# A change to a kernel

A Trainium2 kernel in raw Bass. Each change is traced through the code before it is run; then its result is given, and at the end why.

## The inputs

From the reference program:

~~~python
kernel_name = 'mk_gnn_preln_d1_gnn_r64_0878eb'
_drawn_inputs = setup_inputs
def setup_inputs(seed: int=0):
    np.random.seed(seed)
    _w = jnp.asarray
    def _rec_inputs():
        import jax
        import jax.numpy as jnp
        _gk = jax.random.key(seed)
        x = -0.000202 + 1 * jax.random.normal(jax.random.fold_in(_gk, 1), (100000, 64), jnp.float32)
        src = jax.random.randint(jax.random.fold_in(_gk, 2), (25000,), 0, 100000, jnp.int32)
        dst = jax.random.randint(jax.random.fold_in(_gk, 3), (25000,), 0, 100000, jnp.int32)
        _o = jnp.argsort(dst, stable=True)
        src = src[_o]
        dst = dst[_o]
        edge_attr_32 = 0.000189758 + 1.00013 * jax.random.normal(jax.random.fold_in(_gk, 11), (25000, 32), jnp.float32)
        return (x, src, dst, edge_attr_32)
    x, src, dst, edge_attr_32 = _rec_inputs()
    def _L0_gnn_setup():
        import jax, jax.numpy as jnp
        import numpy as np
        N_NODES = 100000
        N_EDGES = 25000
        NODE_F = 64
        EDGE_F = 32
        BN_EPS = 1e-05
        key = jax.random.key(seed)
        ks = jax.random.split(key, 8)
        in_dim = 2 * NODE_F + EDGE_F
        scale = 1.0 / np.sqrt(in_dim)
        return {'node_attrs': jax.random.normal(ks[0], (N_NODES, NODE_F), jnp.float32), 'edge_index': jax.random.randint(ks[1], (2, N_EDGES), 0, N_NODES, jnp.int64), 'edge_attrs': jax.random.normal(ks[2], (N_EDGES, EDGE_F), jnp.float32), 'W_f': jax.random.normal(ks[3], (in_dim, NODE_F), jnp.float32) * scale, 'b_f': jnp.zeros((NODE_F,), jnp.float32), 'W_s': jax.random.normal(ks[4], (in_dim, NODE_F), jnp.float32) * scale, 'b_s': jnp.zeros((NODE_F,), jnp.float32), 'gamma': jnp.ones((NODE_F,), jnp.float32), 'beta': jnp.zeros((NODE_F,), jnp.float32)}
    _L0_gnn_all = _L0_gnn_setup()
    _L0_gnn_in = {k: v for k, v in _L0_gnn_all.items() if k in ('W_f', 'b_f', 'W_s', 'b_s', 'gamma', 'beta')}
    del _L0_gnn_all
    return {'x': x, 'src': src, 'dst': dst, 'edge_attr_32': edge_attr_32, 'L0_gnn_W_f': _L0_gnn_in['W_f'], 'L0_gnn_b_f': _L0_gnn_in['b_f'], 'L0_gnn_W_s': _L0_gnn_in['W_s'], 'L0_gnn_b_s': _L0_gnn_in['b_s'], 'L0_gnn_gamma': _L0_gnn_in['gamma'], 'L0_gnn_beta': _L0_gnn_in['beta']}
def setup_inputs(seed=0):
    import zlib
    import numpy as np
    out = dict(_drawn_inputs(seed))
    spreads = {'L0_gnn_b_f': (0.0, 0.8),
     'L0_gnn_b_s': (0.0, 0.8),
     'L0_gnn_gamma': (1.0, 0.2),
     'L0_gnn_beta': (0.0, 0.1)}
    factors = {}
    for name, (base, spread) in spreads.items():
        noise = np.random.default_rng([zlib.crc32(name.encode()), seed]).standard_normal(out[name].shape)
        drawn = base * np.exp(spread * noise) if base else spread * noise
        out[name] = jnp.asarray(drawn.astype(out[name].dtype))
    for name, factor in factors.items():
        out[name] = (out[name] * factor).astype(out[name].dtype)
    return out
~~~

## The kernel

This version passes the check below. Parts that the changes do not touch are left out, as marked.

~~~python
from contextlib import ExitStack
import concourse.bass as bass
from concourse import mybir
F32 = mybir.dt.float32
BF16 = mybir.dt.bfloat16
I32 = mybir.dt.int32
ALU = mybir.AluOpType
ACT = mybir.ActivationFunctionType
AX = mybir.AxisListType
P = 128
NODES, EDGES, F, EF = 100000, 25000, 64, 32
EPS = 1e-5
TILES = 4
GATHERED = 2 * TILES
BULK = 16
ROWS = GATHERED + BULK
E_COLS = EDGES // P
E_REST = EDGES - P * E_COLS
ALL_TILES = E_COLS + 1
GROUPS = ALL_TILES // TILES
LAST = GROUPS - 1
N_ROWS = NODES // P
N_REST = NODES - P * N_ROWS
LAST_ROWS = N_ROWS - BULK * LAST
UNROLL = 6
ITERS = LAST // UNROLL
SKEW = 4
STEPS = GROUPS + SKEW
SLOTS = 3
G_SLOTS = 6
SPILL = 19
KEPT_ROWS = (GROUPS - SPILL) * BULK
ACC_FIRST = 8
CATCH_UP = (24, 32, 40)
ZERO_PARTS = 16
ZERO_EARLY = 5
DUMP = (TILES + 1) * P
# ... lines 38 to 40 left out
S_BLK = 32
K_BLK = 32
BLOCKS = [(r, min(S_BLK, SPILL * BULK - r)) for r in range(0, SPILL * BULK, S_BLK)]
SPILLED_BLOCKS = len(BLOCKS)
BLOCKS += [(r, min(K_BLK, N_ROWS - r)) for r in range(SPILL * BULK, N_ROWS, K_BLK)]
NB = len(BLOCKS)
M_BUFS = 9
SQ_ROWS = 20
SQ_BANKS = (4, 5, 6)
Y_ROWS = 32
BANK_ROWS = 8
PSUM_BANKS = 8
Y_FIRST = 4
Y_BLOCK = 12
Y_AHEAD = 3
WHOLE_SHIFTS = 4
TAIL_ROWS = 13
TAIL_SQ = 5
SPLIT = 3
class Group:
    def __init__(self, it, off):
        self.it, self.off = it, off
    def back(self, n):
        return Group(self.it, self.off - n)
    @property
    def known(self):
        return isinstance(self.it, int)
    @property
    def n(self):
        return self.it * UNROLL + self.off
    def slot(self, ring):
        return self.off % ring
    def uses(self, ring):
        return self.it * (UNROLL // ring) + self.off // ring
    def exists(self):
        return not self.known or 0 <= self.n < GROUPS
    def nodes(self):
        return not self.known or SKEW <= self.n < STEPS
    @property
    def first_row(self):
        return 0 if self.exists() else GATHERED
    @property
    def end_row(self):
        return ROWS if self.nodes() else GATHERED
def wait_group(eng, sem, g, per=1):
    if not g.known or g.n >= 0:
        eng.wait_ge(sem, per * (g.n + 1) if per > 1 else g.n + 1)
def in_steps(g):
    return not g.known or 0 <= g.n < STEPS
def run_groups(eng, step, extra):
    for u in range(UNROLL):
        step(Group(0, u))
    with eng.Fori(1, ITERS) as it:
        for u in range(UNROLL):
            step(Group(it, u))
    for u in range(GROUPS - LAST + extra):
        step(Group(ITERS, u))
def build(nc, x, src, dst, ea, w_f, b_f, w_s, b_s, gamma, beta, out, msgs, y_spill):
    x_rows = x[0:P * N_ROWS, :].rearrange("(p r) f -> p r f", p=P)
    ea_tiles = ea[0:P * E_COLS, :].rearrange("(p t) f -> p t f", p=P)
    m_rows = msgs[0:P * N_ROWS, :].rearrange("(p r) f -> p r f", p=P)
    out_rows = out[0:P * N_ROWS, :].rearrange("(p r) f -> p r f", p=P)
    with ExitStack() as outer:
        def sem(name):
            return outer.enter_context(nc.semaphore(name))
        def keep(name, shape, dt=F32):
            return outer.enter_context(nc.sbuf_tensor(name, shape, dt))
        y_kept = keep("y_kept", [P, KEPT_ROWS, F])
        ones = keep("ones", [P, P])
        ident = keep("ident", [P, P])
        eps_col = keep("eps_col", [P, 1])
# ... lines 112 to 117 left out
def stage_one(nc, sem, x, src, dst, ea, w_f, b_f, w_s, b_s, msgs, y_spill,
              x_rows, ea_tiles, m_rows, y_kept, ones, ident, eps_col, one_col, msg_sum):
    with ExitStack() as ctx:
        def sb(name, shape, dt=F32):
            return ctx.enter_context(nc.sbuf_tensor(name, shape, dt))
        def ps(name, shape):
            return ctx.enter_context(nc.psum_tensor(name, shape, F32))
# ... lines 125 to 222 left out
        X_LAST, EA_LAST = 2, 3
# ... lines 224 to 267 left out
            def load(g):
                if g.nodes():
                    load_nodes(g)
                if g.exists():
                    load_edges(g)
# ... lines 273 to 302 left out
        def _(pool):
            pool.sem_inc(slots_free, UNROLL - 1)
            pool.memset(ident[:, :], 0.0).then_inc(masks_set, 1)
            pool.memset(upto[:, :], 1.0).then_inc(masks_set, 1)
            pool.wait_ge(masks_set, 2)
            pool.affine_select(out=ident[:, :], in_=ident[:, :], compare_op=ALU.not_equal, fill=1.0,
                               base=0, pattern=[[-1, P]], channel_multiplier=1).then_inc(masks_made, 1)
            pool.affine_select(out=upto[:, :], in_=upto[:, :], compare_op=ALU.is_ge, fill=0.0,
                               base=0, pattern=[[-1, P]], channel_multiplier=1).then_inc(masks_made, 1)
            def gather(n, tiles):
                if n >= G_SLOTS:
                    pool.wait_ge(centred, n - G_SLOTS + 1)
                for j in tiles:
                    for c in range(2):
                        pool.indirect_dma_start(
                            xg[:, n % G_SLOTS, 2 * j + c, :], None, x,
                            bass.IndirectOffsetOnAxis(ap=ids[:, c, n * TILES + j:n * TILES + j + 1], axis=0),
                        ).then_inc(gathered[n % G_SLOTS], 16)
            def accumulate(n):
                pool.wait_ge(comb_copied, n + 1)
                pool.wait_ge(target_done, n + 1)
                if n:
                    pool.wait_ge(accumulated, 16 * TILES * n)
                pool.sem_inc(slots_free, 1)
                for j in range(TILES):
                    pool.indirect_dma_start(
                        msgs, bass.IndirectOffsetOnAxis(ap=target[:, n % UNROLL, j:j + 1], axis=0),
                        comb[:, n % UNROLL, j, :], None, compute_op=ALU.add,
                    ).then_inc(accumulated, 16)
            pool.wait_ge(ids_main, 32)
            behind = 0
            for n in range(GROUPS):
                if n == LAST:
                    pool.wait_ge(ids_rest, 64)
                gather(n, range(0, TILES // 2))
                if n in CATCH_UP:
                    accumulate(behind)
                    behind += 1
                gather(n, range(TILES // 2, TILES))
                if n == ACC_FIRST:
                    pool.wait_ge(table_zeroed, 16 * (ZERO_PARTS + 2))
                if n >= ACC_FIRST:
                    accumulate(behind)
                    behind += 1
            for n in range(behind, GROUPS):
                accumulate(n)
            pool.wait_ge(accumulated, 16 * ALL_TILES)
# ... lines 350 to 383 left out
            def stage_sources(g):
                wait_group(dve, target_done, g.back(UNROLL))
                dve.tensor_copy(own_b[:, g.slot(UNROLL), :, :], src_b[:, :, bass.ds(g.n * TILES, TILES)])
                dve.tensor_copy(own[:, g.slot(UNROLL), :],
                                src_f[:, bass.ds(g.n * TILES, TILES)]).then_inc(own_staged, 1)
            def less_mean(g, rows, x_of):
                n = rows.stop - rows.start
                return dve.scalar_tensor_tensor(
                    out=xc[:, g.slot(2), rows, :], in0=row_sum[:, rows].unsqueeze(2).to_broadcast([P, n, F]),
                    scalar=-1.0 / F, in1=x_of, op0=ALU.mult, op1=ALU.add)
# ... lines 394 to 404 left out
            def centre_edges(g):
                slot, rows = g.slot(G_SLOTS), slice(0, GATHERED)
                dve.wait_ge(gathered[slot], 16 * GATHERED * g.uses(G_SLOTS) + 16 * GATHERED)
                wait_group(dve, centred, g.back(1))
                dve.tensor_reduce(row_sum[:, rows], xg[:, slot, :, :], AX.X, ALU.add).then_inc(edges_summed, 1)
                wait_group(dve, edges_summed, g)
                wait_group(dve, z_turned, g.back(2))
                less_mean(g, rows, xg[:, slot, :, :]).then_inc(centred, 1)
            def sum_squares(g):
                wait_group(dve, squared, g)
                wait_group(dve, lnv_done, g.back(1))
                rows = slice(g.first_row, g.end_row)
                dve.tensor_reduce(row_ssq[:, rows], sq[:, rows, :], AX.X, ALU.add).then_inc(ssq_done, 1)
            def count_not_later(g, b):
                if b == 0:
                    wait_group(dve, src_spread, g)
                    wait_group(dve, later_done, g.back(1))
                ins = dve.scalar_tensor_tensor(
                    out=not_later[:, b, :], in0=ps_src[:, b, :], scalar=own[:, g.slot(UNROLL), b:b + 1],
                    in1=upto[:, :], op0=ALU.is_equal, op1=ALU.mult, accum_out=no_later[:, b:b + 1])
                if b == TILES - 1:
                    ins.then_inc(not_later_done, 1)
# ... lines 427 to 441 left out
            def softplus(g):
                wait_group(dve, spl_done, g)
                wait_group(dve, msg_done, g.back(1))
                wait_group(dve, gate_done, g.back(1))
                dve.scalar_tensor_tensor(out=soft[:, :, :], in0=ps_v[g.slot(2)][:, :, :], scalar=0.0, in1=spl[:, :, :],
                                         op0=ALU.max, op1=ALU.add).then_inc(soft_done, 1)
            def normalise(g):
                wait_group(dve, rstd_done, g)
                rows = slice(g.first_row, g.end_row)
                h = xc[:, g.slot(2), rows, :]
                dve.scalar_tensor_tensor(out=h, in0=h, scalar=0.0,
                                         in1=row_rstd[:, rows].unsqueeze(2)
                                         .to_broadcast([P, g.end_row - g.first_row, F]),
                                         op0=ALU.max, op1=ALU.mult).then_inc(h_done, 1)
# ... lines 456 to 472 left out
            def message(g):
                wait_group(dve, gate_done, g)
                wait_group(dve, comb_done, g.back(1))
                dve.tensor_tensor(msg[:, :, :], gate[:, :, :], soft[:, :, F:2 * F], ALU.mult).then_inc(msg_done, 1)
# ... lines 477 to 547 left out
            def square(g):
                wait_group(act, centred, g)
                wait_group(act, ssq_done, g.back(1))
                rows = slice(g.first_row, g.end_row)
                act.activation(sq[:, rows, :], xc[:, g.slot(2), rows, :], ACT.Square).then_inc(squared, 1)
            def rstd(g):
                wait_group(act, ssq_done, g)
                wait_group(act, rstd_done, g.back(1))
                rows = slice(g.first_row, g.end_row)
                act.activation(row_lnv[:, rows], row_ssq[:, rows], ACT.Ln, bias=eps_col[:, 0:1],
                               scale=1.0 / F).then_inc(lnv_done, 1)
                wait_group(act, lnv_done, g)
                wait_group(act, h_done, g.back(1))
                act.activation(row_rstd[:, rows], row_lnv[:, rows], ACT.Exp, scale=-0.5).then_inc(rstd_done, 1)
            def gates(g):
                wait_group(act, soft_done, g)
                wait_group(act, msg_done, g.back(1))
                act.activation(gate[:, :, :], soft[:, :, 0:F], ACT.Exp, scale=-1.0).then_inc(gate_done, 1)
            def copy_turned(g):
                wait_group(act, ea_turned, g)
                wait_group(act, v_done, g.back(1))
                act.activation(ea_t[:, :], ps_e, ACT.Copy).then_inc(ea_copied, 1)
                wait_group(act, z_turned, g)
                act.activation(z_t[:, :, :], ps_z[:, :, :], ACT.Copy).then_inc(z_copied, 1)
            def softplus_log(g):
                wait_group(act, v_done, g)
                wait_group(act, soft_done, g.back(1))
                act.activation(spl[:, :, :], ps_v[g.slot(2)][:, :, :], ACT.Abs).then_inc(spl_steps, 1)
                act.wait_ge(spl_steps, 2 * g.n + 1)
                act.activation(spl[:, :, :], spl[:, :, :], ACT.Exp, scale=-1.0).then_inc(spl_steps, 1)
                act.wait_ge(spl_steps, 2 * g.n + 2)
                act.activation(spl[:, :, :], spl[:, :, :], ACT.Ln, bias=one_col[:, 0:1]).then_inc(spl_done, 1)
# ... lines 580 to 592 left out
            def copy_comb(g):
                wait_group(act, comb_done, g)
                wait_group(act, slots_free, g)
                act.activation(comb[:, g.slot(UNROLL), :, :], ps_c, ACT.Copy).then_inc(comb_copied, 1)
            def spill(g):
                wait_group(act, y_done, g)
                row = (g.n - SKEW) * BULK
                act.dma_start(y_spill[:, bass.ds(row, BULK), :],
                              y_kept[:, bass.ds(row, BULK), :]).then_inc(spilled, 16)
# ... lines 602 to 637 left out
            def turn_edges(g):
                extra = 16 * (EA_LAST - 1) if g.known and g.n == LAST else 0
                pe.wait_ge(ea_loaded[g.slot(SLOTS)], 16 * g.uses(SLOTS) + 16 + extra)
                wait_group(pe, ea_copied, g.back(1))
                wait_group(pe, comb_copied, g.back(2))
                pe.transpose(ps_e, eas[:, g.slot(SLOTS), :, :].rearrange("p t f -> p (t f)"),
                             ident[:, :]).then_inc(ea_turned, 1)
# ... lines 645 to 653 left out
            def turn_z(g):
                wait_group(pe, h_done, g)
                wait_group(pe, z_copied, g.back(1))
                for j in range(TILES):
                    ins = pe.transpose(ps_z[:, j, :],
                                       xc[:, g.slot(2), 2 * j:2 * j + 2, :].rearrange("p c f -> p (c f)"),
                                       ident[:, :])
                ins.then_inc(z_turned, 1)
# ... lines 662 to 688 left out
            def step(g):
                if g.back(3).exists():
                    combine(g.back(3))
                if g.back(1).exists():
                    turn_z(g.back(1))
                    turn_edges(g.back(1))
                    products(g.back(1))
                    spread_sources(g.back(1))
            run_groups(pe, step, 3)
def stage_two(nc, sem, msgs, y_spill, gamma, beta, out, m_rows, out_rows, y_kept, ones, ident, eps_col, msg_sum):
    with ExitStack() as ctx:
        def sb(name, shape, dt=F32):
            return ctx.enter_context(nc.sbuf_tensor(name, shape, dt))
        m_buf = sb("m_buf", [P, M_BUFS, max(n for _, n in BLOCKS), F])
        m_rest = sb("m_rest", [N_REST, F])
        sq_acc = sb("sq_acc", [P, BANK_ROWS, F])
        sq_row = sb("sq_row", [P, F])
        gam = sb("gam", [P, F])
        bet = sb("bet", [P, F])
        mean = sb("mean", [P, F])
        mean2 = sb("mean2", [P, F])
        var = sb("var", [P, F])
        lnv = sb("lnv", [P, F])
        scale = sb("scale", [P, F])
        shift = sb("shift", [P, F])
        part = sb("part", [P, SPLIT, F], BF16)
        left = sb("left", [P, SPLIT, F])
        own_part = sb("own_part", [P, SPLIT, F], BF16)
        shift_row = sb("shift_row", [P, F], BF16)
        ones_b = sb("ones_b", [SPLIT, P], BF16)
        gram_diag = sb("gram_diag", [P, 2, F])
        sq_tail = sb("sq_tail", [P, F])
        blank = sb("blank", [SPLIT, BANK_ROWS, F], BF16)
        ps_all = ctx.enter_context(nc.psum_tensor("ps_all", [P, 2 * Y_ROWS, F], F32))
        ps_sq = [ps_all[:, i * BANK_ROWS:(i + 1) * BANK_ROWS, :] for i in SQ_BANKS]
        last_bank = (PSUM_BANKS - 1) * BANK_ROWS
        ps_gram = ps_all[:, last_bank:last_bank + 2, :].rearrange("p r f -> p (r f)")
        ps_tot = ps_all[:, last_bank + 2, :]
        m_loaded = [sem(f"m_loaded{i}") for i in range(M_BUFS)]
        tail_loaded = sem("tail_loaded")
        rest_loaded = sem("rest_loaded")
        affine_loaded = sem("affine_loaded")
        y_loaded = [sem(f"y_loaded{i}") for i in range(SPILLED_BLOCKS)]
        rows_squared = sem("rows_squared")
        acc_cleared = sem("acc_cleared")
        rows_added = sem("rows_added")
        acc_reduced = sem("acc_reduced")
        tail_reduced = sem("tail_reduced")
        blank_set = sem("blank_set")
        banks_blank = sem("banks_blank")
        block_crossed = sem("block_crossed")
        diag_taken = sem("diag_taken")
        total_ready = sem("total_ready")
        var_ready = sem("var_ready")
        ln_ready = sem("ln_ready")
        rstd_ready = sem("rstd_ready")
        chain = sem("chain")
        shift_ready = sem("shift_ready")
        split_steps = sem("split_steps")
        split_done = sem("split_done")
        scaled = sem("scaled")
        y_copied = sem("y_copied")
        y_summed = sem("y_summed")
        added = sem("added")
        rest_done = sem("rest_done")
        stored = [sem(f"stored{i}") for i in range(M_BUFS)]
        rest_stored = sem("rest_stored")
        tail_at = BLOCKS[-1][1] - TAIL_ROWS
        def pieces(b):
            n = BLOCKS[b][1]
            if b == NB - 1:
                return [(0, tail_at, BANK_ROWS), (tail_at, TAIL_ROWS, TAIL_SQ)]
            return [(0, n, n * SQ_ROWS // S_BLK)]
        chunks = [(b, r, min(BANK_ROWS, r0 + q - r)) for b in range(NB) for r0, _, q in pieces(b)
                  for r in range(r0, r0 + q, BANK_ROWS)]
        def chunks_of(b):
            return len([c for c in chunks if c[0] <= b])
        held = list(range(NB - M_BUFS, NB))
        order = held + list(range(SPILLED_BLOCKS, NB - M_BUFS)) + list(range(SPILLED_BLOCKS))
        assert len(order) == NB
        rest_row = (LAST - SPILL) * BULK + LAST_ROWS
        def buf_of(i):
            return order[i] % M_BUFS if i < M_BUFS else order[i % M_BUFS] % M_BUFS
        def loads_of(i):
            b = buf_of(i)
            return len([k for k in range(NB) if k % M_BUFS == b]) + len(
                [k for k in range(M_BUFS, i + 1) if buf_of(k) == b])
        def stores_of(i):
            return len([k for k, _, _ in y_parts if k <= i and buf_of(k) == buf_of(i)])
        def y_of(b):
            n = BLOCKS[b][1]
            r0 = BLOCKS[b if b >= SPILLED_BLOCKS else order[takes[b]]][0] - SPILL * BULK
            return y_kept[:, r0:r0 + n, :]
# ... lines 782 to 785 left out
        y_loads = sorted(takes, key=lambda b: takes[b])
        def part_rows(i):
            return {0: BANK_ROWS, 1: Y_ROWS // 2, NB - 2: BANK_ROWS, NB - 1: BANK_ROWS}.get(i, Y_ROWS)
        y_parts = [(i, r, min(part_rows(i), BLOCKS[b][1] - r)) for i, b in enumerate(order)
                   for r in range(0, BLOCKS[b][1], part_rows(i))]
        def sums_of(i):
            return len([k for k, _, _ in y_parts if k <= i])
        bank_of = []
        for _, _, n in y_parts:
            bank_of.append(sum((m + BANK_ROWS - 1) // BANK_ROWS for _, _, m in y_parts[:len(bank_of)]) % PSUM_BANKS)
            assert bank_of[-1] * BANK_ROWS + n <= PSUM_BANKS * BANK_ROWS
        def banks(k):
            return set(range(bank_of[k], bank_of[k] + (y_parts[k][2] + BANK_ROWS - 1) // BANK_ROWS))
        def ps_y(k):
            return ps_all[:, bank_of[k] * BANK_ROWS:bank_of[k] * BANK_ROWS + y_parts[k][2], :]
        def held_by(k):
            return max([j + 1 for j in range(k) if banks(j) & banks(k)], default=0)
        block = ctx.enter_context(nc.Block())
        @block.sync
        def _(sp):
            for b, (r0, _) in enumerate(BLOCKS):
                if b >= M_BUFS:
                    sp.wait_ge(rows_squared, chunks_of(b - M_BUFS))
                    sp.wait_ge(block_crossed, b - M_BUFS + 1)
                for r, n, _ in pieces(b):
                    sp.dma_start(m_buf[:, b % M_BUFS, r:r + n, :], m_rows[:, r0 + r:r0 + r + n, :]
                                 ).then_inc(tail_loaded if r else m_loaded[b % M_BUFS], 16)
            def load_y(b):
                r0, n = BLOCKS[b]
                sp.wait_ge(y_copied, sums_of(takes[b]))
                sp.dma_start(y_of(b), y_spill[:, r0:r0 + n, :]).then_inc(y_loaded[b], 16)
            for b in y_loads[:Y_AHEAD]:
                load_y(b)
            for i in range(M_BUFS, NB):
                r0, n = BLOCKS[order[i]]
                sp.wait_ge(stored[buf_of(i)], 16 * stores_of(i - M_BUFS))
                sp.dma_start(m_buf[:, buf_of(i), 0:n, :], m_rows[:, r0:r0 + n, :]).then_inc(m_loaded[buf_of(i)], 16)
                for b in y_loads[Y_AHEAD + i - M_BUFS:Y_AHEAD + i - M_BUFS + 1]:
                    load_y(b)
        @block.scalar
        def _(act):
            act.dma_start(m_rest[:, :], msgs[P * N_ROWS:NODES, :]).then_inc(rest_loaded, 16)
            for to, row in ((gam, gamma), (bet, beta)):
                act.dma_start(to[:, :], row.rearrange("(a f) -> a f", a=1).to_broadcast([P, F])
                              ).then_inc(affine_loaded, 16)
            def copy_y(k):
                i, r, n = y_parts[k]
                if order[i] < SPILLED_BLOCKS:
                    act.wait_ge(y_loaded[order[i]], 16)
                act.activation(ps_y(k), y_of(order[i])[:, r:r + n, :], ACT.Copy).then_inc(y_copied, 1)
            act.wait_ge(banks_blank, 1)
            for k, (b, r, n) in enumerate(chunks):
                if k >= len(ps_sq):
                    act.wait_ge(rows_added, k - len(ps_sq) + 1)
                act.wait_ge(m_loaded[b % M_BUFS], 16 * (b // M_BUFS + 1))
                if b == NB - 1 and r >= tail_at:
                    act.wait_ge(tail_loaded, 16)
                act.activation(ps_sq[k % len(ps_sq)][:, 0:n, :], m_buf[:, b % M_BUFS, r:r + n, :], ACT.Square
                               ).then_inc(rows_squared, 1)
                if k + 1 == chunks_of(b) and Y_BLOCK <= b < Y_BLOCK + Y_FIRST:
                    copy_y(b - Y_BLOCK)
            act.wait_ge(var_ready, 1)
            act.activation(lnv[:, :], var[:, :], ACT.Ln, bias=eps_col[:, 0:1]).then_inc(ln_ready, 1)
            act.wait_ge(ln_ready, 1)
            act.activation(var[:, :], lnv[:, :], ACT.Exp, scale=-0.5).then_inc(rstd_ready, 1)
            copied = Y_FIRST
            for k in range(-1, len(y_parts)):
                if k >= 0:
                    i, r, n = y_parts[k]
                    r0 = BLOCKS[order[i]][0] + r
                    act.wait_ge(added, k + 1)
                    act.dma_start(out_rows[:, r0:r0 + n, :], m_buf[:, buf_of(i), r:r + n, :]
                                  ).then_inc(stored[buf_of(i)], 16)
                while copied < len(y_parts) and held_by(copied) <= k + 1:
                    if max(banks(copied)) == PSUM_BANKS - 1 and not held_by(copied):
                        act.wait_ge(banks_blank, 2)
                    copy_y(copied)
                    copied += 1
            act.wait_ge(rest_done, 3)
            act.dma_start(out[P * N_ROWS:NODES, :], m_rest[:, :]).then_inc(rest_stored, 16)
            for k in range(M_BUFS):
                last = max(i for i in range(NB) if buf_of(i) == k)
                act.wait_ge(stored[k], 16 * stores_of(last))
            act.wait_ge(rest_stored, 16)
        @block.tensor
        def _(pe):
            def clear(bank):
                return pe.matmul(ps_all[:, bank * BANK_ROWS:(bank + 1) * BANK_ROWS, :], ones_b[:, :], blank[:, :, :],
                                 start=True, stop=True, skip_group_check=True)
            def add_shift(k):
                _, _, n = y_parts[k]
                pe.wait_ge(y_copied, k + 1)
                for c in range(0, n, BANK_ROWS):
                    w = min(BANK_ROWS, n - c)
                    if k < WHOLE_SHIFTS:
                        ins = pe.matmul(ps_y(k)[:, c:c + w, :], ones[0:1, :],
                                        shift[0:1, :].unsqueeze(1).to_broadcast([1, w, F]),
                                        start=False, stop=True, skip_group_check=True)
                    else:
                        ins = pe.matmul(ps_y(k)[:, c:c + w, :], ones_b[:, :],
                                        shift_row[0:SPLIT, :].unsqueeze(1).to_broadcast([SPLIT, w, F]),
                                        start=False, stop=True, skip_group_check=True)
                ins.then_inc(y_summed, 1)
            def cross(rows, w, start):
                return pe.matmul(ps_gram[0:w, 0:w], rows, rows, start=start, stop=True, skip_group_check=True)
            pe.wait_ge(blank_set, 1)
            for bank in range(PSUM_BANKS - 1):
                ins = clear(bank)
            ins.then_inc(banks_blank, 1)
            begun = False
            for b in range(NB):
                pe.wait_ge(m_loaded[b % M_BUFS], 16 * (b // M_BUFS + 1))
                for r0, n, q in pieces(b):
                    if r0:
                        pe.wait_ge(tail_loaded, 16)
                    for r in range(r0 + q, r0 + n, 2):
                        w = min(2, r0 + n - r)
                        ins = cross(m_buf[:, b % M_BUFS, r:r + w, :].rearrange("p r f -> p (r f)"), w * F, not begun)
                        begun = True
                ins.then_inc(block_crossed, 1)
                if b == M_BUFS:
                    pe.wait_ge(rest_loaded, 16)
                    cross(m_rest[:, :], F, False)
            pe.wait_ge(acc_reduced, 1)
            pe.wait_ge(tail_reduced, 1)
            pe.wait_ge(diag_taken, 1)
            pe.matmul(ps_tot, ones[:, :], sq_row[:, :], start=True, stop=False)
            pe.matmul(ps_tot, ones[:, :], sq_tail[:, :], start=False, stop=False)
            for c in range(2):
                ins = pe.matmul(ps_tot, ones[:, :], gram_diag[:, c, :], start=False, stop=(c == 1))
            ins.then_inc(total_ready, 1)
            pe.wait_ge(var_ready, 1)
            clear(PSUM_BANKS - 1).then_inc(banks_blank, 1)
            pe.wait_ge(shift_ready, 1)
            for k in range(len(y_parts)):
                if k == WHOLE_SHIFTS:
                    pe.wait_ge(split_done, 1)
                add_shift(k)
        @block.gpsimd
        def _(pool):
            pool.wait_ge(shift_ready, 1)
            for k in range(SPLIT):
                pool.tensor_copy(part[:, k, :], shift[:, :] if k == 0 else left[:, k, :]).then_inc(split_steps, 1)
                pool.wait_ge(split_steps, 1 + 2 * k)
                if k < SPLIT - 1:
                    pool.tensor_tensor(left[:, k + 1, :], shift[:, :] if k == 0 else left[:, k, :], part[:, k, :],
                                       ALU.subtract).then_inc(split_steps, 1)
                    pool.wait_ge(split_steps, 2 + 2 * k)
            for k in range(SPLIT):
                pool.tensor_scalar(own_part[:, k, :], part[:, k, :], ident[:, k:k + 1], None, ALU.mult
                                   ).then_inc(split_steps, 1)
            pool.wait_ge(split_steps, 3 * SPLIT - 1)
            pool.tensor_tensor(own_part[:, 0, :], own_part[:, 0, :], own_part[:, 1, :], ALU.add).then_inc(split_steps, 1)
            pool.wait_ge(split_steps, 3 * SPLIT)
            pool.tensor_tensor(shift_row[:, :], own_part[:, 0, :], own_part[:, 2, :], ALU.add).then_inc(split_done, 1)
        @block.vector
        def _(dve):
            dve.memset(blank[:, :, :], 0.0)
            dve.memset(ones_b[:, :], 1.0).then_inc(blank_set, 1)
            dve.memset(sq_acc[:, :, :], 0.0).then_inc(acc_cleared, 1)
            dve.tensor_scalar(mean[:, :], msg_sum[:, :], 1.0 / NODES, None, ALU.mult).then_inc(chain, 1)
            dve.wait_ge(chain, 1)
            dve.tensor_tensor(mean2[:, :], mean[:, :], mean[:, :], ALU.mult).then_inc(chain, 1)
            dve.wait_ge(acc_cleared, 1)
            last = len(chunks) - 1
            for k, (_, _, n) in enumerate(chunks[:last]):
                dve.wait_ge(rows_squared, k + 1)
                if k:
                    dve.wait_ge(rows_added, k)
                dve.tensor_tensor(sq_acc[:, 0:n, :], sq_acc[:, 0:n, :], ps_sq[k % len(ps_sq)][:, 0:n, :],
                                  ALU.add).then_inc(rows_added, 1)
            dve.wait_ge(rows_added, last)
            dve.tensor_reduce(sq_row[:, :], sq_acc[:, :, :].rearrange("p r f -> p f r"), AX.X,
                              ALU.add).then_inc(acc_reduced, 1)
            dve.wait_ge(rows_squared, last + 1)
            n = chunks[last][2]
            dve.tensor_reduce(sq_tail[:, :], ps_sq[last % len(ps_sq)][:, 0:n, :].rearrange("p r f -> p f r"), AX.X,
                              ALU.add).then_inc(tail_reduced, 1)
            dve.wait_ge(block_crossed, NB)
            dve.tensor_tensor(gram_diag[:, :, :].rearrange("p r f -> p (r f)"), ps_gram, ident[:, :],
                              ALU.mult).then_inc(diag_taken, 1)
            dve.wait_ge(chain, 2)
            dve.wait_ge(total_ready, 1)
            dve.scalar_tensor_tensor(out=var[:, :], in0=ps_tot, scalar=1.0 / NODES, in1=mean2[:, :],
                                     op0=ALU.mult, op1=ALU.subtract).then_inc(var_ready, 1)
            dve.wait_ge(rstd_ready, 1)
            dve.wait_ge(affine_loaded, 32)
            dve.tensor_tensor(scale[:, :], var[:, :], gam[:, :], ALU.mult).then_inc(chain, 1)
            dve.wait_ge(chain, 3)
            dve.tensor_tensor(mean2[:, :], mean[:, :], scale[:, :], ALU.mult).then_inc(chain, 1)
            dve.wait_ge(chain, 4)
            dve.tensor_tensor(shift[:, :], bet[:, :], mean2[:, :], ALU.subtract).then_inc(shift_ready, 1)
            for k, (i, r, n) in enumerate(y_parts):
                m = m_buf[:, buf_of(i), r:r + n, :]
                dve.wait_ge(m_loaded[buf_of(i)], 16 * loads_of(i))
                dve.tensor_tensor(m, m, scale[:, :].unsqueeze(1).to_broadcast([P, n, F]), ALU.mult).then_inc(scaled, 1)
                dve.wait_ge(scaled, k + 1)
                dve.wait_ge(y_summed, k + 1)
                dve.tensor_tensor(m, m, ps_y(k), ALU.add).then_inc(added, 1)
            dve.tensor_tensor(m_rest[:, :], m_rest[:, :], scale[0:N_REST, :], ALU.mult).then_inc(rest_done, 1)
            dve.wait_ge(rest_done, 1)
            dve.tensor_tensor(m_rest[:, :], m_rest[:, :], y_kept[0:N_REST, rest_row, :], ALU.add).then_inc(rest_done, 1)
            dve.wait_ge(rest_done, 2)
            dve.tensor_tensor(m_rest[:, :], m_rest[:, :], shift[0:N_REST, :], ALU.add).then_inc(rest_done, 1)
_INS = ["x", "src", "dst", "edge_attr_32", "L0_gnn_W_f", "L0_gnn_b_f", "L0_gnn_W_s", "L0_gnn_b_s",
        "L0_gnn_gamma", "L0_gnn_beta"]
def kernel(**inputs):
# ... lines 993 to 997 left out
    for name in _INS:
        a = _np.ascontiguousarray(inputs[name])
        arrays[f"in_{name}_dram"] = a
        args.append(nc.dram_tensor(f"in_{name}_dram", a.shape, mybir.dt.from_np(a.dtype), kind="ExternalInput").ap())
    out = nc.dram_tensor("out_dram", (NODES, F), F32, kind="ExternalOutput").ap()
    msgs = nc.dram_tensor("msgs_dram", (NODES + DUMP, F), F32, kind="Internal").ap()
    y_spill = nc.dram_tensor("y_spill_dram", (P, SPILL * BULK, F), F32, kind="Internal").ap()
# ... lines 1005 to 1008 left out
~~~

## The check

Each version is built for the chip and then run in the instruction-level simulator with its race detector on. The run must end, and the outputs must be finite and agree with the reference within bounds. A version can fail by a data race, a semaphore race, a deadlock, NaN or inf, wrong values, a read of memory that it has not written, or a refusal by the build. The simulator fills memory that was never written with NaN and refuses most reads of bytes that still belong to an earlier tile. The race detector takes semaphore waits and drains, with what follows from them, as order. Queue order serves between TensorE's matmuls and transposes, except in the row-tile case below; on another engine it does not order a compute instruction's write after an earlier compute instruction's read, whatever the distance. It also counts as data races, when nothing orders them, two engines on one PSUM bank and 32-partition quadrant, reads included; two matmuls from different row tiles of one tiling mode into one bank and quadrant; and two Pool instructions in which different Q7 cores both read or both write the same 16 partitions, the cores being counted from each operand's start partition. A wait on an engine's compute instruction covers its earlier compute instructions. Most reads of SBUF or PSUM bytes last written under another tensor's name are refused, padding included.

## Change 1, to the kernel above

~~~diff
--- before.py
+++ after.py
@@ -53,9 +53,8 @@
 Y_FIRST = 4
 Y_BLOCK = 12
 Y_AHEAD = 3
-WHOLE_SHIFTS = 4
-TAIL_ROWS = 13
-TAIL_SQ = 5
+BETA_PARTS = Y_FIRST
+LAST_PIECES = ((0, 16, 8), (16, 8, 0), (24, 5, 5))
 SPLIT = 3
 class Group:
     def __init__(self, it, off):
@@ -700,6 +699,7 @@
         def sb(name, shape, dt=F32):
             return ctx.enter_context(nc.sbuf_tensor(name, shape, dt))
         m_buf = sb("m_buf", [P, M_BUFS, max(n for _, n in BLOCKS), F])
+        m_last = sb("m_last", [P, BLOCKS[-1][1], F])
         m_rest = sb("m_rest", [N_REST, F])
         sq_acc = sb("sq_acc", [P, BANK_ROWS, F])
         sq_row = sb("sq_row", [P, F])
@@ -708,24 +708,23 @@
         mean = sb("mean", [P, F])
         mean2 = sb("mean2", [P, F])
         var = sb("var", [P, F])
-        lnv = sb("lnv", [P, F])
         scale = sb("scale", [P, F])
         shift = sb("shift", [P, F])
         part = sb("part", [P, SPLIT, F], BF16)
-        left = sb("left", [P, SPLIT, F])
+        left = sq_acc[:, 0:SPLIT, :]
         own_part = sb("own_part", [P, SPLIT, F], BF16)
         shift_row = sb("shift_row", [P, F], BF16)
         ones_b = sb("ones_b", [SPLIT, P], BF16)
         gram_diag = sb("gram_diag", [P, 2, F])
         sq_tail = sb("sq_tail", [P, F])
-        blank = sb("blank", [SPLIT, BANK_ROWS, F], BF16)
+        blank = sb("blank", [SPLIT, F], BF16)
         ps_all = ctx.enter_context(nc.psum_tensor("ps_all", [P, 2 * Y_ROWS, F], F32))
         ps_sq = [ps_all[:, i * BANK_ROWS:(i + 1) * BANK_ROWS, :] for i in SQ_BANKS]
         last_bank = (PSUM_BANKS - 1) * BANK_ROWS
         ps_gram = ps_all[:, last_bank:last_bank + 2, :].rearrange("p r f -> p (r f)")
         ps_tot = ps_all[:, last_bank + 2, :]
         m_loaded = [sem(f"m_loaded{i}") for i in range(M_BUFS)]
-        tail_loaded = sem("tail_loaded")
+        last_loaded = [sem(f"last_loaded{i}") for i in range(len(LAST_PIECES))]
         rest_loaded = sem("rest_loaded")
         affine_loaded = sem("affine_loaded")
         y_loaded = [sem(f"y_loaded{i}") for i in range(SPILLED_BLOCKS)]
@@ -740,39 +739,55 @@
         diag_taken = sem("diag_taken")
         total_ready = sem("total_ready")
         var_ready = sem("var_ready")
-        ln_ready = sem("ln_ready")
         rstd_ready = sem("rstd_ready")
         chain = sem("chain")
         shift_ready = sem("shift_ready")
         split_steps = sem("split_steps")
         split_done = sem("split_done")
+        mean_taken = sem("mean_taken")
+        scale_ready = sem("scale_ready")
         scaled = sem("scaled")
         y_copied = sem("y_copied")
         y_summed = sem("y_summed")
         added = sem("added")
         rest_done = sem("rest_done")
-        stored = [sem(f"stored{i}") for i in range(M_BUFS)]
+        stored = [sem(f"stored{i}") for i in range(M_BUFS + 1)]
         rest_stored = sem("rest_stored")
-        tail_at = BLOCKS[-1][1] - TAIL_ROWS
+        assert sum(n for _, n, _ in LAST_PIECES) == BLOCKS[-1][1]
         def pieces(b):
             n = BLOCKS[b][1]
             if b == NB - 1:
-                return [(0, tail_at, BANK_ROWS), (tail_at, TAIL_ROWS, TAIL_SQ)]
+                return list(LAST_PIECES)
             return [(0, n, n * SQ_ROWS // S_BLK)]
-        chunks = [(b, r, min(BANK_ROWS, r0 + q - r)) for b in range(NB) for r0, _, q in pieces(b)
+        def wait_piece(eng, b, j):
+            if b == NB - 1:
+                eng.wait_ge(last_loaded[j], 16)
+            else:
+                eng.wait_ge(m_loaded[b % M_BUFS], 16 * (b // M_BUFS + 1))
+        def m_scan(b, r, n):
+            return m_last[:, r:r + n, :] if b == NB - 1 else m_buf[:, b % M_BUFS, r:r + n, :]
+        chunks = [(b, r, min(BANK_ROWS, r0 + q - r), j) for b in range(NB) for j, (r0, _, q) in enumerate(pieces(b))
                   for r in range(r0, r0 + q, BANK_ROWS)]
         def chunks_of(b):
             return len([c for c in chunks if c[0] <= b])
-        held = list(range(NB - M_BUFS, NB))
-        order = held + list(range(SPILLED_BLOCKS, NB - M_BUFS)) + list(range(SPILLED_BLOCKS))
+        held = list(range(NB - 1 - M_BUFS, NB - 1))
+        order = held + [NB - 1] + list(range(SPILLED_BLOCKS, NB - 1 - M_BUFS)) + list(range(SPILLED_BLOCKS))
         assert len(order) == NB
         rest_row = (LAST - SPILL) * BULK + LAST_ROWS
+        in_ring = [i for i in range(NB) if order[i] != NB - 1]
         def buf_of(i):
-            return order[i] % M_BUFS if i < M_BUFS else order[i % M_BUFS] % M_BUFS
-        def loads_of(i):
-            b = buf_of(i)
-            return len([k for k in range(NB) if k % M_BUFS == b]) + len(
-                [k for k in range(M_BUFS, i + 1) if buf_of(k) == b])
+            return M_BUFS if order[i] == NB - 1 else held[in_ring.index(i) % M_BUFS] % M_BUFS
+        def m_out(i, r, n):
+            return m_last[:, r:r + n, :] if order[i] == NB - 1 else m_buf[:, buf_of(i), r:r + n, :]
+        def wait_m(eng, i):
+            if order[i] == NB - 1:
+                for loaded in last_loaded:
+                    eng.wait_ge(loaded, 16)
+            else:
+                b = buf_of(i)
+                loads = len([k for k in range(NB - 1) if k % M_BUFS == b]) + len(
+                    [k for k in in_ring[M_BUFS:] if k <= i and buf_of(k) == b])
+                eng.wait_ge(m_loaded[b], 16 * loads)
         def stores_of(i):
             return len([k for k, _, _ in y_parts if k <= i and buf_of(k) == buf_of(i)])
         def y_of(b):
@@ -804,23 +819,23 @@
         @block.sync
         def _(sp):
             for b, (r0, _) in enumerate(BLOCKS):
-                if b >= M_BUFS:
+                if M_BUFS <= b < NB - 1:
                     sp.wait_ge(rows_squared, chunks_of(b - M_BUFS))
                     sp.wait_ge(block_crossed, b - M_BUFS + 1)
-                for r, n, _ in pieces(b):
-                    sp.dma_start(m_buf[:, b % M_BUFS, r:r + n, :], m_rows[:, r0 + r:r0 + r + n, :]
-                                 ).then_inc(tail_loaded if r else m_loaded[b % M_BUFS], 16)
+                for j, (r, n, _) in enumerate(pieces(b)):
+                    sp.dma_start(m_scan(b, r, n), m_rows[:, r0 + r:r0 + r + n, :]
+                                 ).then_inc(last_loaded[j] if b == NB - 1 else m_loaded[b % M_BUFS], 16)
             def load_y(b):
                 r0, n = BLOCKS[b]
                 sp.wait_ge(y_copied, sums_of(takes[b]))
                 sp.dma_start(y_of(b), y_spill[:, r0:r0 + n, :]).then_inc(y_loaded[b], 16)
             for b in y_loads[:Y_AHEAD]:
                 load_y(b)
-            for i in range(M_BUFS, NB):
+            for k, i in enumerate(in_ring[M_BUFS:]):
                 r0, n = BLOCKS[order[i]]
-                sp.wait_ge(stored[buf_of(i)], 16 * stores_of(i - M_BUFS))
+                sp.wait_ge(stored[buf_of(i)], 16 * stores_of(in_ring[k]))
                 sp.dma_start(m_buf[:, buf_of(i), 0:n, :], m_rows[:, r0:r0 + n, :]).then_inc(m_loaded[buf_of(i)], 16)
-                for b in y_loads[Y_AHEAD + i - M_BUFS:Y_AHEAD + i - M_BUFS + 1]:
+                for b in y_loads[Y_AHEAD + k:Y_AHEAD + k + 1]:
                     load_y(b)
         @block.scalar
         def _(act):
@@ -834,28 +849,20 @@
                     act.wait_ge(y_loaded[order[i]], 16)
                 act.activation(ps_y(k), y_of(order[i])[:, r:r + n, :], ACT.Copy).then_inc(y_copied, 1)
             act.wait_ge(banks_blank, 1)
-            for k, (b, r, n) in enumerate(chunks):
+            for k, (b, r, n, j) in enumerate(chunks):
                 if k >= len(ps_sq):
                     act.wait_ge(rows_added, k - len(ps_sq) + 1)
-                act.wait_ge(m_loaded[b % M_BUFS], 16 * (b // M_BUFS + 1))
-                if b == NB - 1 and r >= tail_at:
-                    act.wait_ge(tail_loaded, 16)
-                act.activation(ps_sq[k % len(ps_sq)][:, 0:n, :], m_buf[:, b % M_BUFS, r:r + n, :], ACT.Square
-                               ).then_inc(rows_squared, 1)
+                wait_piece(act, b, j)
+                act.activation(ps_sq[k % len(ps_sq)][:, 0:n, :], m_scan(b, r, n), ACT.Square).then_inc(rows_squared, 1)
                 if k + 1 == chunks_of(b) and Y_BLOCK <= b < Y_BLOCK + Y_FIRST:
                     copy_y(b - Y_BLOCK)
-            act.wait_ge(var_ready, 1)
-            act.activation(lnv[:, :], var[:, :], ACT.Ln, bias=eps_col[:, 0:1]).then_inc(ln_ready, 1)
-            act.wait_ge(ln_ready, 1)
-            act.activation(var[:, :], lnv[:, :], ACT.Exp, scale=-0.5).then_inc(rstd_ready, 1)
             copied = Y_FIRST
             for k in range(-1, len(y_parts)):
                 if k >= 0:
                     i, r, n = y_parts[k]
                     r0 = BLOCKS[order[i]][0] + r
                     act.wait_ge(added, k + 1)
-                    act.dma_start(out_rows[:, r0:r0 + n, :], m_buf[:, buf_of(i), r:r + n, :]
-                                  ).then_inc(stored[buf_of(i)], 16)
+                    act.dma_start(out_rows[:, r0:r0 + n, :], m_out(i, r, n)).then_inc(stored[buf_of(i)], 16)
                 while copied < len(y_parts) and held_by(copied) <= k + 1:
                     if max(banks(copied)) == PSUM_BANKS - 1 and not held_by(copied):
                         act.wait_ge(banks_blank, 2)
@@ -863,28 +870,23 @@
                     copied += 1
             act.wait_ge(rest_done, 3)
             act.dma_start(out[P * N_ROWS:NODES, :], m_rest[:, :]).then_inc(rest_stored, 16)
-            for k in range(M_BUFS):
+            for k in range(M_BUFS + 1):
                 last = max(i for i in range(NB) if buf_of(i) == k)
                 act.wait_ge(stored[k], 16 * stores_of(last))
             act.wait_ge(rest_stored, 16)
         @block.tensor
         def _(pe):
             def clear(bank):
-                return pe.matmul(ps_all[:, bank * BANK_ROWS:(bank + 1) * BANK_ROWS, :], ones_b[:, :], blank[:, :, :],
+                return pe.matmul(ps_all[:, bank * BANK_ROWS:(bank + 1) * BANK_ROWS, :], ones_b[:, :],
+                                 blank[:, :].unsqueeze(1).to_broadcast([SPLIT, BANK_ROWS, F]),
                                  start=True, stop=True, skip_group_check=True)
-            def add_shift(k):
+            def add_row(k, weights, row):
                 _, _, n = y_parts[k]
                 pe.wait_ge(y_copied, k + 1)
                 for c in range(0, n, BANK_ROWS):
                     w = min(BANK_ROWS, n - c)
-                    if k < WHOLE_SHIFTS:
-                        ins = pe.matmul(ps_y(k)[:, c:c + w, :], ones[0:1, :],
-                                        shift[0:1, :].unsqueeze(1).to_broadcast([1, w, F]),
-                                        start=False, stop=True, skip_group_check=True)
-                    else:
-                        ins = pe.matmul(ps_y(k)[:, c:c + w, :], ones_b[:, :],
-                                        shift_row[0:SPLIT, :].unsqueeze(1).to_broadcast([SPLIT, w, F]),
-                                        start=False, stop=True, skip_group_check=True)
+                    ins = pe.matmul(ps_y(k)[:, c:c + w, :], weights, row.unsqueeze(1).to_broadcast([row.shape[0], w, F]),
+                                    start=False, stop=True, skip_group_check=True)
                 ins.then_inc(y_summed, 1)
             def cross(rows, w, start):
                 return pe.matmul(ps_gram[0:w, 0:w], rows, rows, start=start, stop=True, skip_group_check=True)
@@ -894,33 +896,32 @@
             ins.then_inc(banks_blank, 1)
             begun = False
             for b in range(NB):
-                pe.wait_ge(m_loaded[b % M_BUFS], 16 * (b // M_BUFS + 1))
-                for r0, n, q in pieces(b):
-                    if r0:
-                        pe.wait_ge(tail_loaded, 16)
+                for j, (r0, n, q) in enumerate(pieces(b)):
+                    if q < n:
+                        wait_piece(pe, b, j)
                     for r in range(r0 + q, r0 + n, 2):
                         w = min(2, r0 + n - r)
-                        ins = cross(m_buf[:, b % M_BUFS, r:r + w, :].rearrange("p r f -> p (r f)"), w * F, not begun)
+                        ins = cross(m_scan(b, r, w).rearrange("p r f -> p (r f)"), w * F, not begun)
                         begun = True
                 ins.then_inc(block_crossed, 1)
+                if Y_BLOCK < b <= Y_BLOCK + BETA_PARTS:
+                    pe.wait_ge(affine_loaded, 32)
+                    add_row(b - Y_BLOCK - 1, ones[0:1, :], bet[0:1, :])
                 if b == M_BUFS:
                     pe.wait_ge(rest_loaded, 16)
                     cross(m_rest[:, :], F, False)
             pe.wait_ge(acc_reduced, 1)
+            pe.matmul(ps_tot, ones[:, :], sq_row[:, :], start=True, stop=False)
+            pe.wait_ge(diag_taken, 1)
+            for c in range(2):
+                pe.matmul(ps_tot, ones[:, :], gram_diag[:, c, :], start=False, stop=False)
             pe.wait_ge(tail_reduced, 1)
-            pe.wait_ge(diag_taken, 1)
-            pe.matmul(ps_tot, ones[:, :], sq_row[:, :], start=True, stop=False)
-            pe.matmul(ps_tot, ones[:, :], sq_tail[:, :], start=False, stop=False)
-            for c in range(2):
-                ins = pe.matmul(ps_tot, ones[:, :], gram_diag[:, c, :], start=False, stop=(c == 1))
-            ins.then_inc(total_ready, 1)
+            pe.matmul(ps_tot, ones[:, :], sq_tail[:, :], start=False, stop=True).then_inc(total_ready, 1)
             pe.wait_ge(var_ready, 1)
             clear(PSUM_BANKS - 1).then_inc(banks_blank, 1)
-            pe.wait_ge(shift_ready, 1)
-            for k in range(len(y_parts)):
-                if k == WHOLE_SHIFTS:
-                    pe.wait_ge(split_done, 1)
-                add_shift(k)
+            pe.wait_ge(split_done, 1)
+            for k in range(BETA_PARTS, len(y_parts)):
+                add_row(k, ones_b[:, :], shift_row[0:SPLIT, :])
         @block.gpsimd
         def _(pool):
             pool.wait_ge(shift_ready, 1)
@@ -940,45 +941,58 @@
             pool.tensor_tensor(shift_row[:, :], own_part[:, 0, :], own_part[:, 2, :], ALU.add).then_inc(split_done, 1)
         @block.vector
         def _(dve):
-            dve.memset(blank[:, :, :], 0.0)
+            dve.memset(blank[:, :], 0.0)
             dve.memset(ones_b[:, :], 1.0).then_inc(blank_set, 1)
             dve.memset(sq_acc[:, :, :], 0.0).then_inc(acc_cleared, 1)
             dve.tensor_scalar(mean[:, :], msg_sum[:, :], 1.0 / NODES, None, ALU.mult).then_inc(chain, 1)
             dve.wait_ge(chain, 1)
             dve.tensor_tensor(mean2[:, :], mean[:, :], mean[:, :], ALU.mult).then_inc(chain, 1)
             dve.wait_ge(acc_cleared, 1)
+            def take_mean(k):
+                i, r, n = y_parts[k]
+                m = m_out(i, r, n)
+                dve.wait_ge(rows_squared, chunks_of(order[i]))
+                dve.wait_ge(block_crossed, order[i] + 1)
+                dve.tensor_tensor(m, m, mean[:, :].unsqueeze(1).to_broadcast([P, n, F]), ALU.subtract
+                                  ).then_inc(mean_taken, 1)
             last = len(chunks) - 1
-            for k, (_, _, n) in enumerate(chunks[:last]):
+            for k, (b, _, n, _) in enumerate(chunks[:last]):
                 dve.wait_ge(rows_squared, k + 1)
                 if k:
                     dve.wait_ge(rows_added, k)
                 dve.tensor_tensor(sq_acc[:, 0:n, :], sq_acc[:, 0:n, :], ps_sq[k % len(ps_sq)][:, 0:n, :],
                                   ALU.add).then_inc(rows_added, 1)
+                if k + 1 == chunks_of(b) and order[0] + 2 <= b < order[0] + 2 + BETA_PARTS:
+                    take_mean(b - order[0] - 2)
             dve.wait_ge(rows_added, last)
             dve.tensor_reduce(sq_row[:, :], sq_acc[:, :, :].rearrange("p r f -> p f r"), AX.X,
                               ALU.add).then_inc(acc_reduced, 1)
+            dve.wait_ge(block_crossed, NB)
+            dve.tensor_tensor(gram_diag[:, :, :].rearrange("p r f -> p (r f)"), ps_gram, ident[:, :],
+                              ALU.mult).then_inc(diag_taken, 1)
             dve.wait_ge(rows_squared, last + 1)
             n = chunks[last][2]
             dve.tensor_reduce(sq_tail[:, :], ps_sq[last % len(ps_sq)][:, 0:n, :].rearrange("p r f -> p f r"), AX.X,
                               ALU.add).then_inc(tail_reduced, 1)
-            dve.wait_ge(block_crossed, NB)
-            dve.tensor_tensor(gram_diag[:, :, :].rearrange("p r f -> p (r f)"), ps_gram, ident[:, :],
-                              ALU.mult).then_inc(diag_taken, 1)
             dve.wait_ge(chain, 2)
             dve.wait_ge(total_ready, 1)
             dve.scalar_tensor_tensor(out=var[:, :], in0=ps_tot, scalar=1.0 / NODES, in1=mean2[:, :],
                                      op0=ALU.mult, op1=ALU.subtract).then_inc(var_ready, 1)
+            dve.wait_ge(var_ready, 1)
+            dve.tensor_scalar(var[:, :], var[:, :], EPS, -0.5, ALU.add, ALU.mult).then_inc(rstd_ready, 1)
             dve.wait_ge(rstd_ready, 1)
             dve.wait_ge(affine_loaded, 32)
-            dve.tensor_tensor(scale[:, :], var[:, :], gam[:, :], ALU.mult).then_inc(chain, 1)
-            dve.wait_ge(chain, 3)
+            dve.tensor_tensor(scale[:, :], var[:, :], gam[:, :], ALU.mult).then_inc(scale_ready, 1)
+            dve.wait_ge(scale_ready, 1)
             dve.tensor_tensor(mean2[:, :], mean[:, :], scale[:, :], ALU.mult).then_inc(chain, 1)
-            dve.wait_ge(chain, 4)
-            dve.tensor_tensor(shift[:, :], bet[:, :], mean2[:, :], ALU.subtract).then_inc(shift_ready, 1)
+            dve.wait_ge(mean_taken, BETA_PARTS)
             for k, (i, r, n) in enumerate(y_parts):
-                m = m_buf[:, buf_of(i), r:r + n, :]
-                dve.wait_ge(m_loaded[buf_of(i)], 16 * loads_of(i))
+                m = m_out(i, r, n)
+                wait_m(dve, i)
                 dve.tensor_tensor(m, m, scale[:, :].unsqueeze(1).to_broadcast([P, n, F]), ALU.mult).then_inc(scaled, 1)
+                if k == 0:
+                    dve.wait_ge(chain, 3)
+                    dve.tensor_tensor(shift[:, :], bet[:, :], mean2[:, :], ALU.subtract).then_inc(shift_ready, 1)
                 dve.wait_ge(scaled, k + 1)
                 dve.wait_ge(y_summed, k + 1)
                 dve.tensor_tensor(m, m, ps_y(k), ALU.add).then_inc(added, 1)
~~~

### Trace

1. Hunks in order.
- Constants: `WHOLE_SHIFTS`, `TAIL_*` go; `BETA_PARTS` = 4 and `LAST_PIECES` come in.
- New `m_last`; `lnv` dropped; `left` aliases `sq_acc[:, 0:3]`; `blank` shrinks to [3, 64].
- Semaphores: `last_loaded[0..2]`, `mean_taken`, `scale_ready`, a tenth `stored`; `ln_ready` and `tail_loaded` go.
- Helpers: `wait_piece`, `m_scan`, `held`, `order`, `in_ring`, `buf_of`, `m_out`, `wait_m`.
- SP: the last block loads into `m_last`; reloads are indexed by `in_ring`.
- ACT: `Ln` and `Exp` are removed, with the wait on `var_ready`.
- PE: `clear` broadcasts `blank`; `add_row` adds beta early to parts 0 to 3; the `ps_tot` matmuls are reordered.
- DVE: `take_mean`; `gram_diag` moves before `sq_tail`; a new `tensor_scalar` on `var`; `shift` moves into the output loop.

2. Numbers. N_ROWS = 781 and SPILL·BULK = 304. Spilled blocks: nine of 32 rows and one of 16, so 10. Kept blocks cover 477 rows: 14 of 32 and one of 29, so NB = 25. `LAST_PIECES` sums to 29 and the assert holds. held = 15..23, order = 15..23, 24, 10..14, 0..9. Blocks of 32 rows give chunks of 8, 8, 4; block 9 gives 8, 2; block 24 gives 8, 5. That is 73 chunks and last = 72. Chunk 72 uses `ps_sq[0]` (bank 4), chunk 71 bank 6, chunk 70 bank 5. y parts 0 to 3 have 8 rows each in banks 0 to 3. Parts 4 and 5 have 16 rows, in banks 4-5 and 6-7.

3. SBUF per partition in stage two, in bytes: y_kept 30·16·256 = 122880; m_buf 9·32·256 = 73728; m_last 7424; ones and ident 1024; sq_acc 2048; nine [.,64] fp32 tiles (m_rest, sq_row, gam, bet, mean, mean2, var, scale, shift) 2304; part and own_part 768; shift_row 128; ones_b 256; gram_diag 512; sq_tail 256; blank 128; eps_col 4. The total is 211460. The Trainium skill, page "SBUF — State Buffer", gives about 208 KiB usable, which leaves about 1,400 bytes. The further kept tiles (`one_col`, `msg_sum`) stand in left-out lines, so the fit is likely but not closed.

4. The value of rstd. Old code: `Ln` of var + eps, then `Exp` with scale -0.5, giving (var+eps)^-0.5. New code: `dve.tensor_scalar(var, var, EPS, -0.5, ALU.add, ALU.mult)`. Is op1 a power? It is `ALU.mult`, so the result is -0.5·(var+eps). Then `scale = var * gam` is negative, finite, and proportional to the variance. For a variance of 0.3 it gives -0.15·gamma where 1.83·gamma belongs. Both the scaled messages and `shift` are wrong. This holds on every schedule, provided the run ends without an earlier report. The ordering is sound: `wait_ge(var_ready, 1)` precedes it and `wait_ge(rstd_ready, 1)` follows.

5. The removed ACT block took `act.wait_ge(var_ready, 1)` with it. What did it guard? After the chunk loop, k = -1, copied = 4. banks(4) = {4, 5}. Parts 0 to 3 hold banks 0 to 3, so held_by(4) = 0, and the `while` condition 0 <= 0 holds. max(banks) = 5, not 7, so the `banks_blank` wait is skipped. order[1] = 16 >= 10, so `copy_y(4)` skips `y_loaded` too. ACT therefore writes banks 4 and 5 directly after the Square of chunk 72, with no wait in between.

6. Who still uses bank 4? Chunk 72's squares lie in bank 4, rows 0..4. DVE reads them in `dve.tensor_reduce(sq_tail, ps_sq[last % 3][:, 0:n, :] ...)` after `wait_ge(rows_squared, last + 1)`. The last wait ACT made is `rows_added >= 72 - 3 + 1 = 70`, which covers DVE adds up to chunk 69. It does not cover the add of chunk 70 (bank 5) or the `sq_tail` reduce (bank 4). In the old code `var_ready` followed `total_ready`, which followed `tail_reduced` and `acc_reduced`, closing both. Now ACT waits on none of them before `copy_y(4)`. The ACT write and the DVE reads touch the same bytes and nothing orders them. The Trainium skill, page "PSUM — Partial Sum Buffer", states that two engines on one bank and quadrant collide, and that guards go by bank. The Square of chunk 72 and `copy_y(4)` also write the same bytes back to back on ACT without a wait. This is a data race, present in the wait graph on every schedule.

7. `copy_y(5)`: banks {6, 7}, held_by = 0, max = 7, so ACT waits on `banks_blank >= 2`. PE raises that after `var_ready`, which follows every DVE read of banks 6 and 7. Later copies are covered by this wait; of the copies after the chunk loop, only part 4 comes before it.

8. Early `add_row`, b = 13..16, k = 0..3. It waits on `affine_loaded >= 32` and `y_copied >= k+1`. ACT makes copy k after block 12+k. Is there a cycle? SP's load of block b needs `block_crossed >= b-8`, far behind, so none forms. The banks were cleared by a start=True matmul that set the written-bits, so beta adds onto y. The K = 1 matmuls go to banks 0 to 3 while `cross` goes to bank 7, which keeps them in different banks. `y_summed` counts 1..4 here, then continues from k = 4 in order.

9. `take_mean(k)` runs after blocks 17..20 on rows 8k..8k+7 of block 15, in buffer 6. It waits on `rows_squared >= chunks_of(15)` and `block_crossed >= 16`, which covers both readers. Block 24 would have reused buffer 6 but now goes to `m_last`. The later multiply stands behind `wait_ge(mean_taken, 4)`. The formula (m - mean)·scale + y + beta agrees with the old one.

10. Ring counts. For in_ring[9] = i 10, `buf_of` = held[0] % 9 = 6; SP waits on `stored[6] >= 16·stores_of(0)` = 64. `wait_m` for i = 10: blocks 6 and 15 plus one reload give 48. For i = 24, index 23 % 9 = 5 gives buffer 20 % 9 = 2, and SP waits on the stores of in_ring[14] = i 15, index 14 % 9 = 5, the same buffer. `takes` is left out, so the `y_of` slots for spilled blocks are not traced.

11. `ps_tot` start=True waits on `acc_reduced` only, no longer on `diag_taken`. It writes bank 7, while DVE's next instruction after the `sq_row` reduce reads `ps_gram` in bank 7. PE waits on `diag_taken` only after that matmul, and DVE waits on `block_crossed >= 25`, which covers only the cross matmuls. This is a second unordered pair on one bank.

12. `left` aliasing `sq_acc`: Pool waits on `shift_ready`, a later DVE instruction than the `sq_row` reduce, and the tensor name is the same. `block_crossed` for b = 24 sits on the last matmul of piece 1, since piece 2 has no cross rows. `shift` waits on `chain >= 3`, raised by the mean2 multiply.

13. Weighing. A build refusal for space is possible but unlikely (step 3). The races of steps 6 and 11 arise at the end of the scan, before rstd is computed and before outputs are compared, so the race detector should report first. The wrong scale of step 4 would fail the run afterwards in any case. The forecast is a data race on PSUM banks 4-5 or bank 7.

Verdict before the run: it fails with a data race (chance of passing: 1 in 100).

### Result

The version failed with a data race.

~~~text
PsumBankConflict: PSUM bank conflict (core 0): Activation WRITE(ps_all) and the earlier DVE READ(ps_all) both use PSUM bank 5, partitions 0-31, and nothing orders them: the earlier instruction is DVE instruction #1199 and engine Activation is only synchronized with DVE instructions through #1198.
Prior Instruction I-6591 : DVE TensorTensor wait:S[rows_added]>=70 out=[dt.float32@sq_acc_set:[[512, 128], [1, 256]]] in=[dt.float32@sq_acc_set:[[512, 128], [1, 256]], dt.float32@ps_all_set+2560:[[4096, 128], [1, 256]]] op=AluOpType.add  update:S[rows_added]++1
Current Instruction I-5884 : ACT Activation out=[dt.float32@ps_all_set+2048:[[4096, 128], [1, 1024]]] in=[dt.float32@y_kept_set+12288:[[30720, 128], [1, 1024]], 0, 1, 0] func=ActivationFunctionType.Copy  update:S[y_copied]++1
~~~

## Trying a fix

Step 6: the ACT write at offset 2048 is `copy_y(4)`; DVE #1199 is chunk 70's add in bank 5. `tail_reduced` closes banks 4 and 5 without bringing back `var_ready`. Steps 11 and 4 remain: `diag_taken` must precede `ps_tot`'s first matmul, and -0.5 must be an exponent.

~~~diff
--- before.py
+++ after.py
@@ -857,4 +857,5 @@
                 if k + 1 == chunks_of(b) and Y_BLOCK <= b < Y_BLOCK + Y_FIRST:
                     copy_y(b - Y_BLOCK)
+            act.wait_ge(tail_reduced, 1)
             copied = Y_FIRST
             for k in range(-1, len(y_parts)):
@@ -912,6 +913,6 @@
                     cross(m_rest[:, :], F, False)
             pe.wait_ge(acc_reduced, 1)
+            pe.wait_ge(diag_taken, 1)
             pe.matmul(ps_tot, ones[:, :], sq_row[:, :], start=True, stop=False)
-            pe.wait_ge(diag_taken, 1)
             for c in range(2):
                 pe.matmul(ps_tot, ones[:, :], gram_diag[:, c, :], start=False, stop=False)
@@ -980,5 +981,5 @@
                                      op0=ALU.mult, op1=ALU.subtract).then_inc(var_ready, 1)
             dve.wait_ge(var_ready, 1)
-            dve.tensor_scalar(var[:, :], var[:, :], EPS, -0.5, ALU.add, ALU.mult).then_inc(rstd_ready, 1)
+            dve.tensor_scalar(var[:, :], var[:, :], EPS, -0.5, ALU.add, ALU.pow).then_inc(rstd_ready, 1)
             dve.wait_ge(rstd_ready, 1)
             dve.wait_ge(affine_loaded, 32)
~~~

`tail_reduced` follows the adds of chunks 70 and 71 and the bank 4 reduce, and needs nothing ACT does later, so no cycle forms. `diag_taken` needs only the cross matmuls. The power restores the old rstd. The build reached the simulator, so space is settled. The open risks are whether `ALU.pow` is available to `tensor_scalar`, and the left-out `takes` with the new block order. Passing is likely. Chance of passing: 85 in 100.

The patched version was refused by the build.

~~~text
DOES NOT COMPILE: (TensorScalarPtr: I-6606)Source Kernel "kernel:"File "kernel.py",line 983 [INTERNAL_ERROR] [NCC_IXCG864] ISA check failed
 6# 0x000056370A6F359B in bin/walrus_driver
[cut]
~~~

### A second try, on top of the first

The first try's patch fell short: this build refusal stops the run before the race cures can be judged. The message, cut at its end, names a `TensorScalarPtr` near line 983 and an ISA check. The DVE `tensor_scalar` with `ALU.pow` stands there and is the only nearby line that the first try altered, so the power in that DVE form is very likely what is refused. `ALU.mult` in its place builds but gives step 4's wrong scale. The repair must supply (var+eps)^-0.5 by operations known to build. The passing kernel had `Ln` and `Exp` on ACT. They come back in place on `var`, without `lnv`, counted by `rstd_ready`, and after the early `copy_y(4)`, so that copy still precedes `var_ready`.

~~~diff
--- before.py
+++ after.py
@@ -858,5 +858,10 @@
                     copy_y(b - Y_BLOCK)
             act.wait_ge(tail_reduced, 1)
-            copied = Y_FIRST
+            copy_y(Y_FIRST)
+            act.wait_ge(var_ready, 1)
+            act.activation(var[:, :], var[:, :], ACT.Ln, bias=eps_col[:, 0:1]).then_inc(rstd_ready, 1)
+            act.wait_ge(rstd_ready, 1)
+            act.activation(var[:, :], var[:, :], ACT.Exp, scale=-0.5).then_inc(rstd_ready, 1)
+            copied = Y_FIRST + 1
             for k in range(-1, len(y_parts)):
                 if k >= 0:
@@ -980,7 +985,5 @@
             dve.scalar_tensor_tensor(out=var[:, :], in0=ps_tot, scalar=1.0 / NODES, in1=mean2[:, :],
                                      op0=ALU.mult, op1=ALU.subtract).then_inc(var_ready, 1)
-            dve.wait_ge(var_ready, 1)
-            dve.tensor_scalar(var[:, :], var[:, :], EPS, -0.5, ALU.add, ALU.pow).then_inc(rstd_ready, 1)
-            dve.wait_ge(rstd_ready, 1)
+            dve.wait_ge(rstd_ready, 2)
             dve.wait_ge(affine_loaded, 32)
             dve.tensor_tensor(scale[:, :], var[:, :], gam[:, :], ALU.mult).then_inc(scale_ready, 1)
~~~

ACT reads `var` after `var_ready`, waits between its two writes, and DVE reads it only at `rstd_ready` 2, so the order is closed and no cycle forms. The value is again the passing kernel's. `copy_y(4)` stays behind `tail_reduced`, and the loop resumes at part 5 behind `banks_blank`. The risk left is a fault that the build refusal hid, such as the left-out `takes`; passing is likely. Chance of passing: 88 in 100.

The patched version passed the check.

The pass confirms the three mends together; no hunk ran alone, and the patched version was not run on a chip. The patch cures the race. It gives up the move of rstd to DVE and the `sq_row` matmul's start before `diag_taken`. The bank wait could also stand in the `while` loop, beside `banks_blank`, if `copy_y(4)` stayed in that loop (not run).

"`diag_taken` needs only the cross matmuls" is false: DVE first passes `dve.wait_ge(rows_added, last)`. "so that copy still precedes `var_ready`" holds for ACT's wait, not for its raise.

## Why change 1 failed

The deciding rule is the check's: two engines on one PSUM bank and quadrant need an order. The Trainium skill, page "PSUM — Partial Sum Buffer", agrees: a collision raises an error and gives wrong reads or dropped writes. Before the change, `act.wait_ge(var_ready, 1)` protected the copy, as `var_ready` follows all DVE reads of `ps_sq`. A run on a chip would be harmed whenever the copy overlaps or precedes the add (not run).

The trace in hindsight. Steps 5 and 6 decided it. A phrase of step 6 is false. It says "The last wait ACT made is `rows_added >= 72 - 3 + 1 = 70`"; `wait_piece` follows it with `last_loaded[2] >= 16`, so the `rows_added` wait is only ACT's last wait on VectorE. The finding stands.

The first result settles the space doubt of step 3, which rested on left-out tiles: the build accepted the kernel. Step 10 left the spilled `y_of` slots open because `takes` is not printed; the patched version passed with them as they are. The bank 4 pair of step 6, the bank 7 race of step 11 and the wrong scale of step 4 were not run to a report.

To carry over. When a computation moves off an engine, list the waits that leave with it and check which of that engine's later reads and writes relied on them, above all where a PSUM bank passes from one use to another. A reuse count such as `held_by` covers only the users it enumerates, not the bank's earlier role.
